# A change to a kernel

A Trainium2 kernel in raw Bass. Each change is traced through the code before it is run; then its result is given, and at the end why.

## The inputs

From the reference program:

~~~python
kernel_name = 'mk_decoder_postln_d1_seqx_r8_d3d1ed'
~~~

The reference program's inputs, by name, type and shape:

~~~text
x: float32 [64, 64, 256]
ctx_2048: float32 [64, 64, 256]
L0_attn_qkv_w: float32 [768, 256]
L0_attn_qkv_b: float32 [768]
L0_attn_out_w: float32 [256, 256]
L0_attn_out_b: float32 [256]
L0_attn_alibi_slopes: float32 [16]
L0_xattn_Wh: float32 [2, 128, 128]
L0_xattn_wg_w: float32 [256, 256]
L0_xattn_wo_w: float32 [256, 256]
L0_xattn_gn_gamma: float32 [256]
L0_xattn_gn_beta: float32 [256]
L0_ffn_gate_w: float32 [64, 256]
L0_ffn_experts_w1: float32 [64, 176, 256]
L0_ffn_experts_w2: float32 [64, 256, 176]
L0_ffn_shared_gate_up: float32 [704, 256]
L0_ffn_shared_down: float32 [256, 352]
~~~

## The kernel

This version passes the check below. Parts that the changes do not touch are left out, as marked.

~~~python
from contextlib import ExitStack
import math
import numpy as np
import concourse.bass as bass
from concourse import mybir
F32 = mybir.dt.float32
BF16 = mybir.dt.bfloat16
I32 = mybir.dt.int32
U32 = mybir.dt.uint32
ACT = mybir.ActivationFunctionType
ALU = mybir.AluOpType
AX = mybir.AxisListType.X
P = 128
B, S, D = 64, 64, 256
T = B * S
NT = T // P
H, HD = 16, 16
VD = HD + 1
RH = 2
E, I, K = 64, 176, 6
# ... lines 21 to 23 left out
SE = (0, P, SH - P)
BLOCKS = T * K // P + E
# ... lines 26 to 33 stand in the diff
ORD = NT + 1
ORDER = [8 * m + 2 * g + par for g in range(4) for m in range(2) for par in range(2)]
LN_EPS, GN_EPS = 1e-5, 1e-3
PAGE = ("need", "start", "filled", "beyond", "taken", "base", "place", "moved", "top")
# ... lines 38 to 41 left out
UW = 2 * (IM + IQ) + 2 * D
QUAD_CREDIT = {"ux_evac": 4, "silu_done": 5, "y_evac": 6}
# ... lines 44 to 50 stand in the diff
        sems = {}
        def sem(name):
            if name not in sems:
                sems[name] = ctx.enter_context(nc.semaphore(name))
            return sems[name]
        def ev(name, t):
            n = PER_TILE.get(name, 1)
            return sem(name), (t + 1 + CREDIT) * n
# ... lines 59 to 67 left out
        def tiles(eng, lags, ways=2):
            deep = -(-max(l for l, _ in lags) // ways) * ways
            for s in range(deep):
                for l, f in lags:
                    if s - l >= 0:
                        f((s - l) // ways, (s - l) % ways)
            with eng.Fori(0, (NT - deep) // ways) as i:
                for r in range(ways):
                    for l, f in lags:
                        f(i + (deep + r - l) // ways, (r - l) % ways)
            for s in range(NT, NT + deep):
                for l, f in lags:
                    if 0 <= s - l < NT:
                        f((s - l) // ways, (s - l) % ways)
        def expert_of(group, v):
            return (group & (E - 1)) + ((group >> (4 + 2 * v)) & 3) if v else group & (E - 1)
        def quad(name, q):
            return sem(name), q + 1 + QUAD_CREDIT[name]
        def quads(eng, lags, looked_up=(), table=None, per=1, top=1 << 12):
            deep = 4
            looped = eng.value_load(looped_n[0:1, 0:1], min_val=T * K // P // 8 - deep // 2, max_val=BLOCKS // 8 - deep // 2)
            def words_of(q):
                return [eng.value_load(table[0:1, bass.ds(q * per + v, 1)], min_val=0, max_val=top - 1) for v in range(per)]
            def run(k_of, wanted, words=None, then=None):
                for s in range(2):
                    word = words[s] if words else None
                    for n, (l, f) in enumerate(lags):
                        if wanted(s - l):
                            k, u = k_of(s - l), (s - l) % 2
                            if f in looked_up:
                                if word is None:
                                    word = words_of(2 * k + u)
                                f(k, u, *word)
                            else:
                                f(k, u)
                        if n == 0 and then is not None:
                            then(s)
            for g in range(deep // 2):
                run(lambda x: (x + 2 * g) // 2, lambda x: x + 2 * g >= 0)
            if looked_up:
                first_q = deep - max(l for l, f in lags if f in looked_up)
                ahead = []
                for n in range(2 * per):
                    reg = eng.alloc_register()
                    ahead.append(reg)
                    eng.reg_load(reg, table[0:1, first_q * per + n:first_q * per + n + 1])
            with eng.Fori(0, looped) as i:
                if looked_up:
                    words = [[eng.snap(ahead[r * per + v], min_val=0, max_val=top - 1) for v in range(per)] for r in range(2)]
                    def load_ahead(s):
                        for n in range(s * per, (s + 1) * per):
                            eng.reg_load(ahead[n], table[0:1, bass.ds(i * (2 * per) + (first_q + 2) * per + n, 1)])
                    run(lambda x: i + (deep + x) // 2, lambda x: True, words, load_ahead)
                else:
# ... lines 122 to 127 stand in the diff
            return consts[name][0]
        first_consts = ("ident", "wht", "wqkv", "bqk", "bv", "kpar", "rel", "causal", "slopes", "wout", "bout",
                        "tri_f")
        kc = "(c p) n -> p c n"
        ident = const("ident", a["ident"], [P, P])
# ... lines 133 to 147 left out
        beta = const("beta", a["beta"], [P, 2])
        wgate = const("wgate", a["gate_t"].rearrange(kc, p=P), [P, 2, E])
        pair = const("pair", a["pair"], [P, P])
        tri_f = const("tri_f", a["tri"], [P, P])
# ... lines 152 to 158 stand in the diff
        ones = sb("ones", [P, P], BF16)
        bqs = sb("bqs", [P, 2])
        m2 = sb("m2", [P, RH, P])
        eps = sb("eps", [P, 2])
# ... lines 163 to 169 stand in the diff
        def part(shape):
            n = math.prod(shape)
# ... lines 172 to 175 left out
        xtall = part([NT, 2, P])
# ... lines 177 to 183 left out
        bias = part([H, S])
# ... lines 185 to 215 left out
        topm = [sb(f"topm{u}", [P, 8]) for u in range(2)]
# ... lines 217 to 224 stand in the diff
        pages = [sb(f"pages{u}", [P, E]) for u in range(2)]
        taken_pages = part([NT, E])
# ... lines 227 to 229 left out
        row = [sb(f"row{u}", [P, ROW]) for u in range(4)]
# ... lines 231 to 243 left out
        packed = sb("packed", [1, BW // 4], I32)
# ... lines 245 to 259 left out
        ur = carve(8, ROW)
        uxt = carve(16, P)
        x_used[0] = NT * 2 * P
        uw = carve(8, UW)
# ... lines 264 to 274 stand in the diff
        ps_q, ps_k = ([psum[:, 0, (2 * m + i) * P:(2 * m + i + 1) * P] for m in range(2)] for i in range(2))
# ... lines 276 to 290 left out
        ps_uy = psum[:, 4:8, 0:D]
        block = ctx.enter_context(nc.Block())
        def rows(t):
            return bass.ds(t * P, P)
        def slot(buf, t):
            names = "bcd"[:len(buf.shape) - 2]
            spaced = " ".join(names)
            return buf[:, bass.ds(t, 1)].rearrange(f"p a {spaced} -> p (a {names[0]}) {' '.join(names[1:])}")
        def load(eng, dst, src, name):
            eng.dma_start(dst, src).then_inc(sem(name), 16)
        def ld(name, k, u, n=1):
            return sem(f"{name}{u}"), 16 * n * (k + 1)
# ... lines 303 to 308 left out
                eng.dma_start(junk[0:1, n:n + 1], a["ident"][0:1, n:n + 1]).then_inc(sem(name), 16)
        def two(stage):
            return lambda k, u: stage(2 * k + u // 2, u % 2)
        primed = [0]
        n_first, n_late = 16 * len(first_consts), 16 * (len(consts) - len(first_consts) + 2)
        def settle(eng):
            eng.sem_inc(sem("waits_passed"), 1)
        @block.sync
        def _(sp):
            for name in first_consts:
                sp.dma_start(consts[name][0][:], consts[name][1]).then_inc(sem("first_consts"), 16)
# ... lines 320 to 322 left out
            sp.wait_ge(sem("zeroed"), 5)
            def load_a(k, u):
                t = 2 * k + u
                sp.wait_ge(*ev("xnb_done", t - 2))
                load(sp, xn[u][:], a["x"][rows(2 * k + u), :], f"xn_ld{u}")
            def fill(k, u):
                for i in range(2):
                    sp.dma_start(listd[bass.ds((2 * (2 * k + u) + i) * FILL * P, FILL * P), :]
                                 .rearrange("(h p) n -> p h n", p=P), zeros[:]).then_inc(sem("filled"), 16)
            tiles(sp, [(0, load_a), (0, fill)])
            def load_b(k, u):
                t = 4 * k + u
                sp.wait_ge(*ev("a_added", t - 4))
                load(sp, cbt[u][:], a["ctx_t"][:, bass.ds(t * P, P)].rearrange("(c p) n -> p c n", p=P), f"cbt_ld{u}")
            tiles(sp, [(0, load_b)], ways=4)
            def load_c(k, u):
# ... lines 339 to 345 stand in the diff
                  .then_inc(sem("w_ld"), 16)
            for i in range(WS):
                if i:
                    sp.wait_ge(sem("w_ld"), 16 * i)
                load_weights(i, i)
            sp.wait_ge(sem("tables"), 1)
            with sp.Fori(1, E // WS) as k:
                for i in range(WS):
                    e = WS * k + i
                    done = sp.value_load(first[0:1, bass.ds(e - WS + 1, 1)], min_val=0, max_val=BLOCKS)
                    sp.wait_ge(sem("w_ld"), 16 * e)
                    settle(sp)
                    sp.wait_ge(sem("w_copied"), done + 4 * CREDIT)
# ... lines 359 to 372 stand in the diff
            credit(pe, "qk_ready", "v_ready", "s_ready", "pt_ready", "o_ready", "ot_ready", "r_ready",
                   "xbt_ready", "mxt_ready", "a_added", "zw_ready", "co_ready", "ct_ready",
                   "cr_ready", "x2t_ready", "lg_ready", "gu_ready", "rank_ready", "sd_ready",
                   "ux_ready", "h_ready", "y_ready")
# ... lines 377 to 381 left out
            def project_v(k, u):
                t = 2 * k + u
                pe.wait_ge(*ld("xt_ld", k, u))
# ... lines 385 to 590 left out
                m.then_inc(sem("y_ready"), 1)
            def b_up(k, u):
                q = 2 * k + u
                pe.wait_ge(*quad("ux_evac", q))
                pe.wait_ge(*quad("silu_done", q - 1))
                pe.wait_ge(*ev("w_copied", q))
# ... lines 597 to 609 left out
            def b_x_t(k, u):
                q = 2 * k + u
                pe.wait_ge(sem(f"ur_ld{u}"), 64 * (k + 1))
                pe.wait_ge(*quad("ux_evac", q - 1))
                for v in range(4):
                    for c in range(2):
                        m = pe.transpose(ps_ux[:, v // 2, (2 * (v % 2) + c) * P:(2 * (v % 2) + c + 1) * P],
                                         ur[:, 4 * u + v, c * P:(c + 1) * P], ident[:])
                m.then_inc(sem("ux_ready"), 1)
            quads(pe, [(3, b_down), (2, b_up), (1, b_x_t)])
        @block.scalar
# ... lines 621 to 627 stand in the diff
            act.wait_ge(sem("bqs_done"), 1)
            act.wait_ge(sem("vbd_zeroed"), 6)
            act.wait_ge(sem("m2_ready"), 1)
            act.activation(m2[:], ps_ot, ACT.Copy).then_inc(sem("m2_done"), 1)
# ... lines 632 to 645 left out
            def norm_apply(name, t, u, src, dst=None):
                act.wait_ge(*ev(name + "_rstd", t))
                _, _, _, _, rs, y = ln[name, u]
                act.activation(y[:] if dst is None else dst, src, ACT.Identity, bias=shift[name, u][1][:],
                               scale=rs[:]).then_inc(sem(name + "_done"), 1)
# ... lines 651 to 690 left out
            def xbt_evac(k, u):
                t = 2 * k + u
                act.wait_ge(*ev("xbt_ready", t))
                act.activation(slot(xtall, t), ps_bt, ACT.Copy).then_inc(sem("xbt_evac"), 1)
            tiles(act, [(0, xbt_evac)])
            def z_evac(k, u):
# ... lines 697 to 699 left out
                act.activation(zt[u][:], ps_z, ACT.Copy).then_inc(sem("z_evac"), 1)
            def w_evac(k, u):
# ... lines 702 to 704 left out
                act.activation(wt[u][:], ps_w, ACT.Relu).then_inc(sem("w_evac"), 1)
            def group_apply(k, u):
# ... lines 707 to 709 left out
                act.activation(ln["gn", u][5][:], ps_co, ACT.Identity, bias=pair_sh[u][:, 0:1],
                               scale=pair_rs[u][:, 0:1]).then_inc(sem("gn_done"), 1)
            def apply2(k, u):
# ... lines 713 to 719 stand in the diff
                               scale=pair_rs[own][:, 1:2]).then_inc(sem("ln2_done"), 1)
            def scale_shift(k, u):
# ... lines 722 to 724 left out
                for c in range(2):
                    q = act.activation(yt[u][:, c, :], ps_ct[:, c, :], ACT.Identity, bias=beta[:, c:c + 1],
                                       scale=gamma[:, c:c + 1])
                q.then_inc(sem("yt_done"), 1)
            def x2t_evac(k, u):
# ... lines 730 to 732 left out
                act.activation(x2t[u][:], ps_x2t, ACT.Copy).then_inc(sem("x2t_evac"), 1)
            def lg_evac(k, u):
# ... lines 735 to 737 left out
                act.activation(lg[u][:, 0:E], ps_lg, ACT.Copy).then_inc(sem("lg_evac"), 1)
            def top6_negative(k, u):
                t = 2 * k + u
                act.wait_ge(*ev("top_done", t))
                act.wait_ge(*ev("wexp_done", t - 2))
                act.activation(ntop[u][:], top[u][:, 0:1], ACT.Copy, scale=-1.0).then_inc(sem("ntop_done"), 1)
# ... lines 744 to 751 stand in the diff
                act.activation(row[u][:, D:D + K], topi[u % 2][:, 0:K], ACT.Copy).then_inc(sem("tope_done"), 1)
            def th_g(k, u):
                t = 2 * k + u
                act.wait_ge(*ev("gu_ready", t))
# ... lines 756 to 762 stand in the diff
            act.wait_ge(*ev("scattered", NT - 1))
# ... lines 764 to 780 stand in the diff
                act.wait_ge(*half("h_ready", q, 0))
# ... lines 782 to 789 left out
            def store_e(k, u):
                t = 4 * k + u
                act.wait_ge(*ev("ln3_done", t))
                act.dma_start(out[rows(t), :], ln["ln3", u][5][:]).then_inc(sem(f"out_st{u}"), 16)
            tiles(act, [(0, apply3), (0, store_e)], ways=4)
            for u in range(4):
                act.wait_ge(sem(f"out_st{u}"), 16 * (NT // 4 + 1))
        @block.gpsimd
        def _(pool):
            pool.memset(eps[:, 0:1], LN_EPS).then_inc(sem("pool_const"), 1)
# ... lines 800 to 807 stand in the diff
            pool.wait_ge(sem("first_consts"), n_first)
            def rstd(name, col, ways=2):
                def stage(k, u):
                    t = ways * k + u
                    _, _, mv, ve, rs, _ = ln[name, u]
                    pool.wait_ge(*ev(name + "_mv", t))
                    pool.tensor_tensor(ve[:], mv[:, 1:2], eps[:, col:col + 1], ALU.add).then_inc(sem(name + "_var"), 1)
                    pool.wait_ge(*ev(name + "_var", t))
                    pool.wait_ge(*ev(name + "_done", t - ways))
                    pool.tensor_tensor(rs[:], ve[:], mhalf[:], ALU.pow)
                    nm, sh_ = shift[name, u]
                    pool.tensor_tensor(nm[:], mv[:, 0:1], minus[:], ALU.mult).then_inc(sem(name + "_pow"), 1)
                    pool.wait_ge(*ev(name + "_pow", t))
                    pool.tensor_tensor(sh_[:], nm[:], rs[:], ALU.mult).then_inc(sem(name + "_rstd"), 1)
                return stage
            def add_bias(k, u):
                t = 2 * k + u
                pool.wait_ge(*ld("xn_ld", k, u))
                pool.wait_ge(*ev("ln1_sum", t - 2))
                pool.tensor_tensor(xnb[u][:], xn[u][:], bout[:], ALU.add).then_inc(sem("xnb_done"), 1)
            tiles(pool, [(0, add_bias), (2, rstd("ln1", 0))])
            pool.wait_ge(sem("filled"), 16 * 2 * NT)
            def pair_rstd(t, u):
# ... lines 831 to 838 left out
                pool.tensor_tensor(pair_sh[u][:], pair_nm[u][:], pair_rs[u][:], ALU.mult).then_inc(sem("pair_done"), 1)
            def pair(k, u):
                pair_rstd(4 * k + u, u % 2)
            def scatter(k, u):
                t = 4 * k + u
                if isinstance(t, int) and t == NT - 3:
                    pair_rstd(NT, NT % 2)
# ... lines 846 to 851 stand in the diff
                                            row[u][:], None).then_inc(sem(f"scatter{u}"), 16)
            def scatter_end(k, u):
                pool.wait_ge(sem(f"scatter{u}"), 16 * K * (k + 1))
# ... lines 855 to 869 stand in the diff
            dve.memset(zeros[:], 0.0).then_inc(sem("zeroed"), 1)
# ... lines 871 to 880 left out
            credit(dve, "k_evac", "s_read", "max_done", "centred", "rinv_done", "o_norm", "ln1_sum",
# ... lines 882 to 889 stand in the diff
                q = dve.scalar_tensor_tensor(bias[:, h, :], rel[:], slopes[:, h:h + 1], causal[:], ALU.mult, ALU.add)
# ... lines 891 to 900 left out
            def norm_mean(name, t, u, ways=2):
                _, st, mv, _, _, _ = ln[name, u]
                dve.wait_ge(*ev(name + "_stat", t))
                dve.wait_ge(*ev(name + "_done", t - ways))
                settle(dve)
                dve.bn_aggr(mv[:], st[:]).then_inc(sem(name + "_mv"), 1)
            def o_inverse(k, u):
# ... lines 908 to 910 left out
                dve.reciprocal(rinv[u][:], ps_o.rearrange("p (h d) -> p h d", d=VD)[:, :, HD]).then_inc(sem("rinv_done"), 1)
# ... lines 912 to 940 left out
            def softmax(k, u):
# ... lines 942 to 950 left out
                dve.tensor_tensor(prob[u][:], prob[u][:], mx[u][:].unsqueeze(2).to_broadcast([P, H, S]),
                                  ALU.subtract).then_inc(sem("centred"), 1)
            tiles(dve, [(0, k_evac), (0, softmax), (3, residual1), (1, o_inverse), (3, sums1), (1, o_norm), (3, mean1)])
            dve.wait_ge(sem("late_consts"), n_late)
            def copy_x1(k, u):
# ... lines 956 to 958 left out
                dve.tensor_copy(xb[u][:], slot(xall, t)).then_inc(sem("xb_done"), 1)
# ... lines 960 to 970 left out
            dve.tensor_tensor(araw[:], ps_ad, decay[:], ALU.mult).then_inc(sem("araw_done"), 1)
# ... lines 972 to 974 left out
            for b in range(2):
                half_ = slice(b * S, (b + 1) * S)
                dve.scalar_tensor_tensor(abd[half_, :, half_], araw[half_, :, :], -1.0, afloor[half_, :, :],
                                         ALU.mult, ALU.max)\
                   .then_inc(sem("abd_done"), 1)
            dve.memset(ones_f[:], 1.0)
            for u in range(2):
                dve.memset(lg[u][:, E:E + 2], HUGE)
                dve.memset(topm[u][:, K:8], HUGE)
                dve.memset(pair_ve[u][:], 1.0)
                dve.memset(pair_nm[u][:], 0.0)
            dve.memset(pages[1][:], float((E - 1) * P))
            dve.tensor_scalar(current[:], iota_e[:, 0:E], float(P), None, ALU.mult).then_inc(sem("pages_begun"), 1)
            dve.wait_ge(sem("pages_begun"), 1)
            def pair_in(name, col, ahead):
                def stage(k, u):
# ... lines 991 to 996 left out
                    dve.tensor_scalar(pair_nm[own][:, col:col + 1], mv[:, 0:1], -1.0, None, ALU.mult)                       .then_inc(sem(name + "_nm"), 1)
# ... lines 998 to 1004 left out
            def gated(k, u):
                t = 2 * k + u
                dve.wait_ge(*ev("yt_done", t))
                dve.wait_ge(*ev("w_evac", t))
                dve.wait_ge(*ev("cr_ready", t - 2))
                dve.tensor_tensor(gt[u][:], yt[u][:], wt[u][:], ALU.mult).then_inc(sem("gt_done"), 1)
            def residual2(k, u):
# ... lines 1012 to 1015 left out
                dve.tensor_tensor(r[:], ps_cr, slot(xall, t), ALU.add).then_inc(sem("ln2_sum"), 1)
# ... lines 1017 to 1022 left out
            def top6(k, u):
                t = 2 * k + u
                dve.wait_ge(*ev("lg_evac", t))
                dve.wait_ge(*ev("wexp_done", t - 2))
                settle(dve)
                dve.max(top[u][:], lg[u][:, 0:E]).then_inc(sem("top_done"), 1)
            def top6_only(k, u):
                t = 2 * k + u
                dve.wait_ge(*ev("top_done", t))
                dve.tensor_copy(topm[u][:, 0:K], top[u][:, 0:K]).then_inc(sem("topm_done"), 1)
            def top6_index(k, u):
# ... lines 1034 to 1036 left out
                dve.max_index(topi[u][:], top[u][:], lg[u][:, 0:E]).then_inc(sem("topi_done"), 1)
            def top6_out(k, u):
                t = 2 * k + u
                dve.wait_ge(*ev("topm_done", t))
                settle(dve)
                dve.match_replace(rest[u][:], topm[u][:], lg[u][:], -HUGE).then_inc(sem("rest_done"), 1)
            def top6_mask(k, u):
                t = 2 * k + u
# ... lines 1045 to 1050 stand in the diff
                dve.wait_ge(*paged("filled", t - 1))
                dve.tensor_tensor(offset[:], ps_before, fill[:], ALU.add)
                dve.tensor_tensor(after[:], ps_total, fill[:], ALU.add).then_inc(sem("rank_read"), 1)
            def page_need(k, u):
                dve.wait_ge(*ev("rank_read", 2 * k + u))
                dve.tensor_scalar(need[:], after[:], float(P), float(P), ALU.is_gt, ALU.mult).then_inc(sem("page_steps"), 1)
            def page_start(k, u):
                t = 2 * k + u
                dve.wait_ge(*paged("need", t))
                dve.tensor_tensor_scan(pages[u][:], ones_f[:], need[:], pages[1 - u][:, E - 1:E], ALU.mult, ALU.add)                   .then_inc(sem("page_steps"), 1)
            def page_filled(k, u):
                dve.tensor_tensor(fill[:], after[:], need[:], ALU.subtract).then_inc(sem("page_steps"), 1)
            def page_beyond(k, u):
                dve.wait_ge(*paged("start", 2 * k + u))
                dve.scalar_tensor_tensor(jump[:], offset[:], float(CHOSEN + P), pages[u][:], ALU.is_ge, ALU.mult)                   .then_inc(sem("page_steps"), 1)
            def page_taken(k, u):
                t = 2 * k + u
                dve.scalar_tensor_tensor(slot(taken_pages, t), after[:], float(P), pages[u][:], ALU.is_gt, ALU.mult)                   .then_inc(sem("page_steps"), 1)
            def page_base(k, u):
                t = 2 * k + u
                dve.wait_ge(*paged("beyond", t))
                dve.scalar_tensor_tensor(base[:], current[:], float(P), jump[:], ALU.add, ALU.max).then_inc(sem("page_steps"), 1)
            def page_place(k, u):
                dve.wait_ge(*paged("base", 2 * k + u))
                dve.tensor_tensor(place[:], offset[:], base[:], ALU.add).then_inc(sem("page_steps"), 1)
            def page_moved(k, u):
                t = 2 * k + u
                dve.wait_ge(*paged("taken", t))
                dve.tensor_tensor(current[:], current[:], slot(taken_pages, t), ALU.max).then_inc(sem("page_steps"), 1)
            def page_top(k, u):
# ... lines 1081 to 1083 left out
            def destinations(k, u):
                t = 4 * k + u
                dve.wait_ge(*paged("top", t))
                dve.wait_ge(*ev("scattered", t - 4))
                dve.tensor_scalar(dest[u][:], top_place[:, 0:K], float(-CHOSEN - P), None, ALU.add).then_inc(sem("dest_done"), 1)
            def shared_gate(k, u):
                t = 2 * k + u
                dve.wait_ge(*ev("th_done", t))
                dve.wait_ge(*ev("sh_done", t - 2))
                dve.scalar_tensor_tensor(sg[u], th[u], 1.0, ps_g, ALU.add, ALU.mult).then_inc(sem("sg_done"), 1)
            def shared_mul(k, u):
                t = 2 * k + u
                dve.wait_ge(*ev("sg_done", t))
                dve.wait_ge(*ev("sd_ready", t - 2))
                dve.scalar_tensor_tensor(sh[u], sg[u], 0.5, ps_u, ALU.mult, ALU.mult).then_inc(sem("sh_done"), 1)
            def add_shared(k, u):
                t = 4 * k + u
                dve.wait_ge(*ev("sd_ready", t))
                dve.wait_ge(*ev("ln2_done", t))
# ... lines 1103 to 1109 stand in the diff
                        (2, two(top6_out)), (2, two(top6_mask))], ways=4)
            steps = [0]
            def done(q):
                steps[0] += 1
                q.then_inc(sem("tab"), 1)
                dve.wait_ge(sem("tab"), steps[0])
# ... lines 1116 to 1119 left out
            dve.tensor_scalar(pages_of, count_of[:, NT - 1:NT].to_broadcast([E, E]), 1.0, None, ALU.add)               .then_inc(sem("pages_done"), 1)
# ... lines 1121 to 1127 left out
            dve.scalar_tensor_tensor(own_b, iota_b[0:E, :], starts[:, 0:1], before_b, ALU.is_ge, ALU.subtract)               .then_inc(sem("own_b_done"), 1)
            done(dve.tensor_tensor(hit_pages, hits, taken_of.unsqueeze(1).to_broadcast([E, NT, NT]), ALU.mult))
            done(dve.tensor_reduce(page_list[:, 1:ORD], hit_pages, AX, ALU.add))
            dve.tensor_scalar(page_list[:, 1:ORD], page_list[:, 1:ORD], float(-SPARE * P), None, ALU.add)               .then_inc(sem("page_list_done"), 1)
            dve.tensor_scalar(page_list[:, 0:1], iota_p[0:E, 0:1], float(P), float(-SPARE * P), ALU.mult, ALU.add)               .then_inc(sem("page_list_done"), 1)
# ... lines 1133 to 1135 left out
            dve.scalar_tensor_tensor(found, within, iota_p[0:ORD, 0:1], ps_page, ALU.is_equal, ALU.mult)               .then_inc(sem("found_done"), 1)
# ... lines 1137 to 1143 left out
            for f in (3, 2, 1):
                done(dve.tensor_tensor(steps_f[:], of_group[:, f, :], of_group[:, 0, :], ALU.subtract))
                done(dve.scalar_tensor_tensor(packed_f[:], packed_f[:], 4.0, steps_f[:], ALU.mult, ALU.add))
            done(dve.scalar_tensor_tensor(packed_f[:], packed_f[:], float(E), of_group[:, 0, :], ALU.mult, ALU.add))
            done(dve.tensor_copy(packed[:], packed_f[:]))
            dve.wait_ge(sem("order_ready"), 1)
# ... lines 1150 to 1157 stand in the diff
                dve.wait_ge(*ev("ux_ready", q))
                dve.wait_ge(*half("h_ready", q - 2, 1))
                for b in range(2):
# ... lines 1161 to 1174 stand in the diff
                    e = expert_of(group, v)
# ... lines 1176 to 1214 stand in the diff
    seen = k <= q
    gam = (np.float32(1) - np.float32(2) ** (-5 - np.arange(RH, dtype=np.float32))).astype(np.float32)
    expo = (k - np.arange(S)[:, None]).astype(np.float32)
# ... lines 1218 to 1220 left out
    tok = np.arange(NT)[None, :, None] * P + p[:, None, None]
    return {
# ... lines 1223 to 1227 left out
        "pair": p[:, None] % S == p[None, :] % S,
        "tri": p[:, None] < p[None, :],
# ... lines 1230 to 1236 stand in the diff
           L0_ffn_experts_w1, L0_ffn_experts_w2, L0_ffn_shared_gate_up, L0_ffn_shared_down):
    import concourse.bacc as bacc
    from concourse.bass_utils import run_bass_kernel_spmd
    rows = np.asarray(x).reshape(T, D)
# ... lines 1241 to 1276 left out
~~~

## The check

Each version is built for the chip and then run in the instruction-level simulator with its race detector on. The run must end, and the outputs must be finite and agree with the reference within bounds. A version can fail by a data race, a semaphore race, a deadlock, NaN or inf, wrong values, a read of memory that it has not written, or a refusal by the build. The simulator fills memory that was never written with NaN and refuses most reads of bytes that still belong to an earlier tile. The race detector takes semaphore waits and drains, with what follows from them, as order. Queue order serves between TensorE's matmuls and transposes, except in the row-tile case below; on another engine it does not order a compute instruction's write after an earlier compute instruction's read, whatever the distance. It also counts as data races, when nothing orders them, two engines on one PSUM bank and 32-partition quadrant, reads included; two matmuls from different row tiles of one tiling mode into one bank and quadrant; and two Pool instructions in which different Q7 cores both read or both write the same 16 partitions, the cores being counted from each operand's start partition. A wait on an engine's compute instruction covers its earlier compute instructions. Most reads of SBUF or PSUM bytes last written under another tensor's name are refused, padding included.

## Change 1, to the kernel above

~~~diff
--- before.py
+++ after.py
@@ -26,8 +26,11 @@
 FILL = 4
 BW = BLOCKS + 8
 WS = 4
-ROW = D + 2 * K
-NOWHERE = 1 << 20
+ROW = D + 16
+SUMS = 2
+EACH = 4 // SUMS
+PRIMED = 2 * EACH
+SUM_ROWS = T + P
 SPARE = BLOCKS - 1
 HUGE = 3e38
 CHOSEN = 1 << 16
@@ -44,7 +47,7 @@
 CREDIT = 6
 def decoder_layer(nc, a, out):
     listd = nc.dram_tensor("expert_rows", ((BLOCKS + 1) * P, ROW), F32, kind="Internal").ap()
-    yd = nc.dram_tensor("expert_results", (T * K, D), F32, kind="Internal").ap()
+    sums = nc.dram_tensor("expert_sums", (SUMS * SUM_ROWS, D), F32, kind="Internal").ap()
     with ExitStack() as ctx:
         def sb(name, shape, dt=F32):
             return ctx.enter_context(nc.sbuf_tensor(name, shape, dt))
@@ -122,6 +125,8 @@
                     run(lambda x: i + (deep + x) // 2, lambda x: True)
             for g in range(deep // 2):
                 run(lambda x: looped + (deep + x + 2 * g) // 2, lambda x: x + 2 * g < 0)
+        def added(q, v):
+            return sem(f"sum{v % SUMS}"), 16 * (EACH * q + v // SUMS + 1 + PRIMED)
         consts = {}
         def const(name, src, shape, dt=F32):
             consts[name] = (sb("c_" + name, shape, dt), src)
@@ -152,7 +157,8 @@
         iota_e = const("iota_e", a["iota_e"], [P, E + 4])
         iota_b = const("iota_b", a["iota_b"], [P, BW])
         iota_p = const("iota_p", a["iota_p"], [P, 1])
-        places = const("places", a["places"], [P, NT, K])
+        token = const("token", a["token"], [P, NT])
+        aside = const("aside", a["aside"], [P, 4])
         sgu = const("sgu", a["sgu_t"].rearrange(kc, p=P), [P, 2, 2 * SH])
         sdn = sb("c_sdn", [P, SC, D])
         tri = sb("tri", [P, P], BF16)
@@ -163,7 +169,7 @@
         mhalf = sb("mhalf", [P, 1])
         minus = sb("minus", [P, 1])
         zeros = sb("zeros", [P, FILL, ROW])
-        junk = sb("junk", [1, 16])
+        junk = sb("junk", [1, 24])
         xall = sb("xall", [P, NT, D])
         arena = sb("arena", [P, NT * 2 * P + 10816])
         taken = [0]
@@ -217,8 +223,8 @@
         top = [sb(f"top{u}", [P, 8]) for u in range(2)]
         topi = [sb(f"topi{u}", [P, 8], U32) for u in range(2)]
         ntop = [sb(f"ntop{u}", [P, 1]) for u in range(2)]
-        wsum, winv = (sb(n, [P, NT]) for n in ("wsum", "winv"))
-        weights = sb("weights", [P, NT, K])
+        wsum, winv = ([sb(f"{n}{u}", [P, 1]) for u in range(2)] for n in ("wsum", "winv"))
+        wexp = [sb(f"wexp{u}", [P, K]) for u in range(2)]
         pair_ve, pair_nm, pair_rs, pair_sh = ([sb(f"pair_{n}{u}", [P, 2]) for u in range(2)] for n in ("ve", "nm", "rs", "sh"))
         fill, after, offset, need, jump, base, place, current = (
             sb(n, [P, E]) for n in ("fill", "after", "offset", "need", "jump", "base", "place", "current"))
@@ -264,11 +270,13 @@
         uhm = carve(8, P)
         uhr = carve(4, P)
         uy = carve(8, D)
-        uplace = sb("uplace", [P, 4, K])
-        uplace_s = [sb(f"uplace_s{u}", [P, 4]) for u in range(2)]
+        ushare = sb("ushare", [P, 4, K])
+        uweight = [sb(f"uweight{u}", [P, 4]) for u in range(2)]
+        utoken = sb("utoken", [P, 4])
+        utaken = sb("utaken", [P, 4])
         udest = [sb(f"udest{u}", [P, 4], I32) for u in range(2)]
-        y6_flat = xtall[:].rearrange("p t c n -> p (t c n)")[:, 0:4 * K * D].rearrange("p (b n) -> p b n", b=4)
-        y6 = [y6_flat[:, b, :].rearrange("p (k n) -> p k n", k=K) for b in range(4)]
+        part_flat = xtall[:].rearrange("p t c n -> p (t c n)")[:, 0:4 * SUMS * D].rearrange("p (b n) -> p b n", b=4)
+        parts = [part_flat[:, b, :].rearrange("p (a n) -> p a n", a=SUMS) for b in range(4)]
         psum = ctx.enter_context(nc.psum_tensor("psum", [P, 8, 512], F32))
         def bank(i, n=2):
             return psum[:, i, 0:n * P].rearrange("p (c n) -> p c n", c=n)
@@ -339,7 +347,13 @@
                 t = 4 * k + u
                 sp.wait_ge(*ev("zw_ready", t - 4))
                 load(sp, cn[u][:], a["ctx"][rows(t), :], f"cn_ld{u}")
-            tiles(sp, [(0, load_c)], ways=4)
+            sums_by_tile = sums.rearrange("(a t) n -> a t n", a=SUMS)
+            def clear_sums(k, u):
+                sp.dma_start(sums_by_tile[:, rows(4 * k + u), :].rearrange("a p n -> p a n"), zeros[:, 0:SUMS, 0:D])\
+                  .then_inc(sem("sums_cleared"), 16)
+            tiles(sp, [(0, load_c), (0, clear_sums)], ways=4)
+            sp.dma_start(sums_by_tile[:, T:SUM_ROWS, :].rearrange("a p n -> p a n"), zeros[:, 0:SUMS, 0:D])\
+              .then_inc(sem("sums_cleared"), 16)
             sp.wait_ge(*ev("zw_ready", NT - 1))
             def load_weights(e, i):
                 sp.dma_start(ring[:, i, :], a["w_experts"][bass.ds(e, 1)].rearrange("a p n -> (a p) n"))\
@@ -359,14 +373,13 @@
                     settle(sp)
                     load_weights(e, i)
             units = sp.value_load(units_n[0:1, 0:1], min_val=T * K // P // 8, max_val=BLOCKS // 8)
-            for u in range(2):
-                sp.wait_ge(sem(f"y_out{u}"), units * 64 + 16)
+            for v in range(SUMS):
+                sp.wait_ge(sem(f"sum{v}"), units * (32 * EACH) + 16 * PRIMED)
                 settle(sp)
             def load_e(k, u):
                 t = 4 * k + u
                 sp.wait_ge(*ev("ln3_sum", t - 4))
-                load(sp, y6[u].rearrange("p k n -> p (k n)"),
-                     yd.rearrange("(t k) n -> t (k n)", k=K)[rows(t), :], f"y6_ld{u}")
+                load(sp, parts[u], sums_by_tile[:, rows(t), :].rearrange("a p n -> p a n"), f"part_ld{u}")
             tiles(sp, [(0, load_e)], ways=4)
         @block.tensor
         def _(pe):
@@ -621,7 +634,7 @@
         def _(act):
             act.preload_act_table(ACT.Exp)
             credit(act, "v_evac", "ln1_done", "gn_done", "ln2_done", "ln3_done", "q_evac", "exp_done", "pt_evac", "ot_evac", "xbt_evac", "z_evac", "w_evac", "yt_done",
-                   "x2t_evac", "lg_evac", "ntop_done", "wexp_done", "tope_done", "th_done",
+                   "x2t_evac", "lg_evac", "ntop_done", "wexp_done", "tope_done", "weights_done", "th_done",
                    "silu_done", "y_evac")
             act.wait_ge(sem("first_consts"), n_first)
             act.activation(bqs[:], bqk[:, 0:2], ACT.Copy, scale=float(HD) ** -0.5).then_inc(sem("bqs_done"), 1)
@@ -713,7 +726,7 @@
                 t = 4 * k + u
                 act.wait_ge(*ev("scattered", t - 4))
                 act.wait_ge(*ev("xsh_done", t - 4))
-                act.activation(row[u][:, D + K:ROW], slot(places, t), ACT.Copy)
+                act.activation(row[u][:, D + 2 * K:D + 2 * K + 1], token[:, bass.ds(t, 1)], ACT.Copy)
                 act.wait_ge(*ev("pair_done", t + 1))
                 own = (u + 1) % 2
                 act.activation(row[u][:, 0:D], ln["ln2", u % 2][0][:], ACT.Identity, bias=pair_sh[own][:, 1:2],
@@ -744,8 +757,14 @@
             def w_exp(k, u):
                 t = 2 * k + u
                 act.wait_ge(*ev("ntop_done", t))
-                act.activation(slot(weights, t), top[u][:, 0:K], ACT.Exp, bias=ntop[u][:],
-                               accum_out=wsum[:, bass.ds(t, 1)]).then_inc(sem("wexp_done"), 1)
+                act.wait_ge(*ev("weights_done", t - 2))
+                act.activation(wexp[u][:], top[u][:, 0:K], ACT.Exp, bias=ntop[u][:],
+                               accum_out=wsum[u][:]).then_inc(sem("wexp_done"), 1)
+            def row_weights(k, u):
+                t = 4 * k + u
+                act.wait_ge(*ev("winv_done", t))
+                act.activation(row[u][:, D + K:D + 2 * K], wexp[u % 2][:], ACT.Copy, scale=winv[u % 2][:, 0:1])\
+                   .then_inc(sem("weights_done"), 1)
             def top6_float(k, u):
                 t = 4 * k + u
                 act.wait_ge(*ev("topi_done", t))
@@ -756,7 +775,7 @@
                 act.wait_ge(*ev("sg_done", t - 2))
                 act.activation(th[u], ps_g, ACT.Tanh, scale=0.5).then_inc(sem("th_done"), 1)
             tiles(act, [(1, two(group_apply)), (2, apply2), (0, two(z_evac)), (3, two(top6_negative)), (1, two(scale_shift)),
-                        (0, two(w_evac)), (3, two(w_exp)), (3, top6_float), (3, two(th_g)), (2, two(x2t_evac)),
+                        (0, two(w_evac)), (3, two(w_exp)), (3, top6_float), (3, two(th_g)), (3, row_weights), (2, two(x2t_evac)),
                         (2, two(lg_evac))], ways=4)
             act.preload_act_table(ACT.Silu)
             act.wait_ge(sem("tables"), 1)
@@ -764,17 +783,21 @@
             def load_rows(k, u, *pages_of_two):
                 q = 2 * k + u
                 act.wait_ge(*ev("ux_ready", q - 2))
-                act.wait_ge(*ev("uplace_done", q - 2))
+                act.wait_ge(*ev("ushare_done", q - 2))
+                act.wait_ge(*ev("utoken_done", q - 2))
                 settle(act)
                 for v in range(4):
                     word = pages_of_two[v // 2]
                     page = word >> 8 if v % 2 else word & 255
                     act.dma_start(ur[:, 4 * u + v, :], listd[bass.ds(page * P, P), :]).then_inc(sem(f"ur_ld{u}"), 16)
             def y_evac(k, u):
-                act.wait_ge(*ev("y_ready", 2 * k + u))
-                act.wait_ge(sem(f"y_out{u}"), 64 * k + 16)
-                act.activation(uy[:, 4 * u:4 * u + 2, :], ps_uy[:, 0:2, :], ACT.Copy)
-                act.activation(uy[:, 4 * u + 2:4 * u + 4, :], ps_uy[:, 2:4, :], ACT.Copy).then_inc(sem("y_evac"), 1)
+                q = 2 * k + u
+                act.wait_ge(*ev("y_ready", q))
+                act.wait_ge(*ev("uweight_done", q))
+                for v in range(4):
+                    act.wait_ge(*added(q - 2, v))
+                    m = act.activation(uy[:, 4 * u + v, :], ps_uy[:, v, :], ACT.Copy, scale=uweight[u][:, v:v + 1])
+                m.then_inc(sem("y_evac"), 1)
             def silu(k, u):
                 q = 2 * k + u
                 act.wait_ge(*ev("y_ready", q - 2))
@@ -800,8 +823,8 @@
             pool.memset(eps[:, 1:2], GN_EPS).then_inc(sem("pool_const"), 1)
             pool.memset(mhalf[:], -0.5).then_inc(sem("pool_const"), 1)
             pool.memset(minus[:], -1.0).then_inc(sem("pool_const"), 1)
-            for h in range(2):
-                pool.dma_start(junk[0:1, 12 + h:13 + h], a["ident"][0:1, h:h + 1]).then_inc(sem(f"y_out{h}"), 16)
+            for h in range(SUMS * PRIMED):
+                pool.dma_start(junk[0:1, 12 + h:13 + h], a["ident"][0:1, h:h + 1]).then_inc(sem(f"sum{h % SUMS}"), 16)
             pool.wait_ge(sem("pool_const"), 4)
             credit(pool, "xnb_done", "ln1_rstd", "ln3_rstd", "scattered", "ln1_var", "ln3_var", "ln1_pow", "ln3_pow",
                    "pair_pow", "pair_done")
@@ -846,6 +869,7 @@
                 pool.wait_ge(*ev("ln2_done", t))
                 pool.wait_ge(*ev("dest_done", t))
                 pool.wait_ge(*ev("tope_done", t))
+                pool.wait_ge(*ev("weights_done", t))
                 settle(pool)
                 for j in range(K):
                     pool.indirect_dma_start(listd, bass.IndirectOffsetOnAxis(ap=dest[u][:, j:j + 1], axis=0),
@@ -855,15 +879,17 @@
                 pool.sem_inc(sem("scattered"), 1)
             tiles(pool, [(1, pair), (4, scatter), (5, scatter_end)], ways=4)
             pool.wait_ge(sem("tables"), 1)
-            def scatter_result(k, u):
+            pool.wait_ge(sem("sums_cleared"), 16 * (NT + 1))
+            def add_result(k, u):
                 q = 2 * k + u
                 pool.wait_ge(*ev("udest_done", q))
                 pool.wait_ge(*quad("y_evac", q))
                 settle(pool)
                 for v in range(4):
-                    pool.indirect_dma_start(yd, bass.IndirectOffsetOnAxis(ap=udest[u][:, v:v + 1], axis=0), uy[:, 4 * u + v, :],
-                                            None, bounds_check=T * K - 1, oob_is_err=False).then_inc(sem(f"y_out{u}"), 16)
-            quads(pool, [(3, scatter_result)])
+                    pool.wait_ge(*added(q - (v < SUMS), (v - SUMS) % 4))
+                    pool.indirect_dma_start(sums, bass.IndirectOffsetOnAxis(ap=udest[u][:, v:v + 1], axis=0), uy[:, 4 * u + v, :],
+                                            None, compute_op=ALU.add).then_inc(sem(f"sum{v % SUMS}"), 16)
+            quads(pool, [(3, add_result)])
             tiles(pool, [(0, rstd("ln3", 0, 4))], ways=4)
         @block.vector
         def _(dve):
@@ -882,8 +908,8 @@
                    "ln1_stat", "ln1_mv", "mxt_evac", "gn_stat", "gn_mv", "gt_done",
                    "ln2_sum", "ln2_stat", "ln2_mv", "top_done", "topi_done",
                    "gn_nm", "ln2_nm", "topm_done", "rest_done", "mask_done", "page_steps",
-                   "rank_read", "dest_done", "sg_done", "sh_done", "xsh_done", "xb_done", "ux_evac", "w_copied",
-                   "udest_done", "uplace_done", "uplaces_done", "ln3_sum", "ln3_stat", "ln3_mv")
+                   "winv_done", "rank_read", "dest_done", "sg_done", "sh_done", "xsh_done", "xb_done", "ux_evac", "w_copied",
+                   "udest_done", "ushare_done", "utoken_done", "uweight_done", "utaken_done", "ln3_sum", "ln3_stat", "ln3_mv")
             dve.wait_ge(sem("first_consts"), n_first)
             dve.scalar_tensor_tensor(tri[:], ident[:], float(CHOSEN), tri_f[:], ALU.mult, ALU.add).then_inc(sem("zeroed"), 1)
             for h in range(H):
@@ -1045,6 +1071,11 @@
                 dve.wait_ge(*ev("rest_done", t))
                 dve.wait_ge(*ev("rank_ready", t - 2))
                 dve.tensor_scalar(chosen[u][:], rest[u][:, 0:E], -HUGE / 2, None, ALU.is_le).then_inc(sem("mask_done"), 1)
+            def weight_sum(k, u):
+                t = 2 * k + u
+                dve.wait_ge(*ev("wexp_done", t))
+                dve.wait_ge(*ev("weights_done", t - 2))
+                dve.reciprocal(winv[u][:], wsum[u][:]).then_inc(sem("winv_done"), 1)
             def page_offsets(k, u):
                 t = 2 * k + u
                 dve.wait_ge(*ev("rank_ready", t))
@@ -1103,7 +1134,7 @@
                 dve.tensor_tensor(slot(xall, t), ps_sd, row[u][:, 0:D], ALU.add).then_inc(sem("xsh_done"), 1)
             tiles(dve, [(5, add_shared), (3, two(page_offsets)), (3, two(page_need)), (1, two(gated)), (3, two(page_start)),
                         (3, two(page_filled)), (3, two(page_beyond)), (3, two(page_taken)), (3, two(page_base)),
-                        (3, two(page_place)), (3, two(page_moved)), (3, two(page_top)), (3, destinations),
+                        (3, two(page_place)), (3, two(page_moved)), (3, two(page_top)), (3, destinations), (3, two(weight_sum)),
                         (3, two(shared_gate)), (1, two(residual2)), (0, two(group_sums)), (3, two(shared_mul)),
                         (1, two(sums2)), (0, two(group_mean)), (2, two(top6)), (0, pair_in("gn", 0, 0)), (1, two(mean2)),
                         (2, two(top6_only)), (2, two(top6_index)), (1, pair_in("ln2", 1, 1)),
@@ -1150,8 +1181,6 @@
             done(dve.tensor_scalar(order_f[:], ps_order[0:1, :], 1.0 / P, float(SPARE), ALU.mult, ALU.add))
             by_two = order_f[:].rearrange("p (g f) -> p f g", f=2)
             done(dve.scalar_tensor_tensor(order[:], by_two[:, 1, :], 256.0, by_two[:, 0, :], ALU.mult, ALU.add))
-            done(dve.reciprocal(winv[:], wsum[:]))
-            done(dve.tensor_tensor(weights[:], weights[:], winv[:].unsqueeze(2).to_broadcast([P, NT, K]), ALU.mult))
             dve.sem_inc(sem("tables"), 1)
             def ux_evac(k, u):
                 q = 2 * k + u
@@ -1161,14 +1190,19 @@
                     m = dve.tensor_copy(uxt[:, 8 * u + 4 * b:8 * u + 4 * b + 4, :],
                                         ps_ux[:, b, :].rearrange("p (c n) -> p c n", c=4))
                 m.then_inc(sem("ux_evac"), 1)
-            def place_mul(k, u, group):
+            def block_share(k, u, group):
                 dve.wait_ge(sem(f"ur_ld{u}"), 64 * (k + 1))
-                dve.wait_ge(*ev("uplaces_done", 2 * k + u - 1))
+                dve.wait_ge(*ev("uweight_done", 2 * k + u - 1))
                 for v in range(4):
                     e = expert_of(group, v)
-                    m = dve.scalar_tensor_tensor(uplace[:, v, :], ur[:, 4 * u + v, D:D + K], iota_e[:, bass.ds(e, 1)],
-                                                 ur[:, 4 * u + v, D + K:ROW], ALU.is_equal, ALU.mult)
-                m.then_inc(sem("uplace_done"), 1)
+                    m = dve.scalar_tensor_tensor(ushare[:, v, :], ur[:, 4 * u + v, D:D + K], iota_e[:, bass.ds(e, 1)],
+                                                 ur[:, 4 * u + v, D + K:D + 2 * K], ALU.is_equal, ALU.mult)
+                m.then_inc(sem("ushare_done"), 1)
+            def block_token(k, u):
+                dve.wait_ge(sem(f"ur_ld{u}"), 64 * (k + 1))
+                dve.wait_ge(*ev("utaken_done", 2 * k + u - 1))
+                dve.tensor_scalar(utoken[:], ur[:, 4 * u:4 * u + 4, D + 2 * K], aside[:, 0:1], None, ALU.subtract)\
+                   .then_inc(sem("utoken_done"), 1)
             def copy_weights(k, u, group):
                 dve.wait_ge(*ev("y_ready", 2 * k + u - 2))
                 for v in range(4):
@@ -1176,39 +1210,44 @@
                     dve.wait_ge(sem("w_ld"), 16 * e + 16)
                     dve.tensor_copy(uw[:, 4 * u + v, :], ring[:, bass.ds(e & (WS - 1), 1), :].rearrange("p a n -> p (a n)"))\
                        .then_inc(sem("w_copied"), 1)
-            def place_sum(k, u):
+            def block_weight(k, u):
                 q = 2 * k + u
-                dve.wait_ge(*ev("uplace_done", q))
-                dve.wait_ge(*ev("udest_done", q - 2))
-                dve.tensor_reduce(uplace_s[u][:], uplace[:], AX, ALU.add).then_inc(sem("uplaces_done"), 1)
-            def place_int(k, u):
-                dve.wait_ge(*ev("uplaces_done", 2 * k + u))
-                dve.wait_ge(sem(f"y_out{u}"), 64 * k + 16)
-                dve.tensor_scalar(udest[u][:], uplace_s[u][:], float(NOWHERE), None, ALU.add)\
-                   .then_inc(sem("udest_done"), 1)
-            quads(dve, [(2, ux_evac), (1, place_mul), (1, place_sum), (1, copy_weights), (2, place_int)],
-                  (copy_weights, place_mul), packed)
-            def add_slot(j):
+                dve.wait_ge(*ev("ushare_done", q))
+                dve.wait_ge(*quad("y_evac", q - 2))
+                dve.tensor_reduce(uweight[u][:], ushare[:], AX, ALU.add).then_inc(sem("uweight_done"), 1)
+            def block_taken(k, u):
+                q = 2 * k + u
+                dve.wait_ge(*ev("uweight_done", q))
+                dve.wait_ge(*ev("utoken_done", q))
+                dve.scalar_tensor_tensor(utaken[:], uweight[u][:], 0.0, utoken[:], ALU.is_gt, ALU.mult)\
+                   .then_inc(sem("utaken_done"), 1)
+            def block_dest(k, u):
+                q = 2 * k + u
+                dve.wait_ge(*ev("utaken_done", q))
+                for v in range(4):
+                    dve.wait_ge(*added(q - 2, v))
+                settle(dve)
+                dve.tensor_tensor(udest[u][:], utaken[:], aside[:], ALU.add).then_inc(sem("udest_done"), 1)
+            quads(dve, [(2, ux_evac), (1, block_share), (1, block_token), (1, block_weight), (1, copy_weights),
+                        (1, block_taken), (2, block_dest)], (copy_weights, block_share), packed)
+            def add_part(j):
                 def stage(k, u):
                     t = 4 * k + u
                     r = ln["ln3", u][0]
                     if j == 0:
-                        dve.wait_ge(*ld("y6_ld", k, u))
+                        dve.wait_ge(*ld("part_ld", k, u))
                         dve.wait_ge(*ev("ln3_done", t - 4))
                     else:
-                        dve.wait_ge(sem(f"e_chain{u % 2}"), (K - 1) * (2 * k + u // 2) + j)
-                    dve.scalar_tensor_tensor(r[:], y6[u][:, j, :], weights[:, bass.ds(t, 1), j:j + 1]
-                                             .rearrange("p a k -> p (a k)"), r[:] if j else slot(xall, t),
-                                             ALU.mult, ALU.add)\
-                       .then_inc(sem(f"e_chain{u % 2}" if j < K - 1 else "ln3_sum"), 1)
+                        dve.wait_ge(sem(f"e_chain{u % 2}"), (SUMS - 1) * (2 * k + u // 2) + j)
+                    dve.tensor_tensor(r[:], parts[u][:, j, :], r[:] if j else slot(xall, t), ALU.add)\
+                       .then_inc(sem(f"e_chain{u % 2}" if j < SUMS - 1 else "ln3_sum"), 1)
                 return stage
             def sums3(k, u):
                 dve.wait_ge(*ev("ln3_sum", 4 * k + u))
                 norm_sums("ln3", 4 * k + u, u, ln["ln3", u][0][:])
             def mean3(k, u):
                 norm_mean("ln3", 4 * k + u, u, 4)
-            tiles(dve, [(2, sums3), (0, add_slot(0)), (1, add_slot(3)), (2, mean3), (0, add_slot(1)), (1, add_slot(4)),
-                        (0, add_slot(2)), (1, add_slot(5))], ways=4)
+            tiles(dve, [(2, sums3), (0, add_part(0)), (1, add_part(1)), (2, mean3)], ways=4)
 def _shape_constants():
     p = np.arange(P)
     q, k = p[:, None] % S, np.arange(S)[None, :]
@@ -1230,7 +1269,8 @@
         "iota_b": np.broadcast_to(np.arange(BW), (P, BW)),
         "iota_p": p[:, None],
         "iota_e": np.broadcast_to(np.arange(E + 4), (P, E + 4)),
-        "places": tok * K + np.arange(K) - NOWHERE,
+        "token": tok[:, :, 0],
+        "aside": T + p[:, None] + np.arange(4)[None, :] % SUMS * SUM_ROWS,
     }
 def kernel(x, ctx_2048, L0_attn_qkv_w, L0_attn_qkv_b, L0_attn_out_w, L0_attn_out_b, L0_attn_alibi_slopes,
            L0_xattn_Wh, L0_xattn_wg_w, L0_xattn_wo_w, L0_xattn_gn_gamma, L0_xattn_gn_beta, L0_ffn_gate_w,
~~~

### Trace

1. Hunks, in order.
- Constants: `ROW` goes from 268 to 272; SUMS=2, EACH=2, PRIMED=4, SUM_ROWS=4224; NOWHERE goes.
- DRAM: `yd` is replaced by `sums`, (8448, 256).
- `added(q, v)`: waits on `sum0`/`sum1`.
- Constants `token`, `aside` replace `places`; `junk` becomes 24 wide.
- `wsum`, `winv`, `wexp` in two copies. `ushare`, `utoken`, `utaken` are single buffers; `uweight`, `udest` have two copies; `parts` lies over `xtall`.
- SP: `clear_sums`, the final wait on `sum{v}`, loads of `parts`.
- Act: token column, `row_weights`, waits in `load_rows`, `y_evac` scaled by `uweight`.
- Pool: eight priming DMAs, scatter waits for `weights_done`, accumulating `add_result`.
- DVE: `weight_sum`; seven stages in `quads`; `add_part`; the end-of-table reciprocal and multiply go.

2. Row columns. `row[u]` is written at 0:256 (`apply2`), 256:262 (`top6_float`), 262:268 (`row_weights`) and 268 (token). The scatter reads `row[u][:]`, 272 columns. Are 269..271 written? No printed line does so; lines 871 to 880 hold DVE setup and are left out. These three columns are later loaded into `ur` but no printed stage reads them: transposes take 0:256, the shares 256:268, the token 268. This stays an open risk of an unwritten read, resting on unseen lines.

3. Clearing. `clear_sums` runs NT=32 times, covering rows 0..4095 of both halves, and the tail DMA covers 4096..4223. Pool waits `16 * (NT + 1)` = 528, the full count. Closed.

4. Credits on the sums. `added(q, v)` = 16*(2q + v//2 + 5). Priming gives each semaphore 64. Pool at q=0: v=0 waits added(-1,2)=16*(-2+1+5)=64; v=2 waits added(0,0)=80; q=1 v=0 waits added(0,2)=96. So accumulates on one semaphore are serialized, as the Trainium skill's DMA page requires for accumulates into the same bytes. The two semaphores address different halves of `sums`. The last SP wait is units*64+64 with 2*units quads of two adds each: exact.
Does the priming itself raise a question? Act and DVE at q=0 wait for 16 and 32 while four priming DMAs per semaphore have no printed wait between them. The skill's DMA page warns that a partial value does not say which DMA landed. No data hangs on those primers, but a wait that different increments can meet is possible here; it stays a secondary risk.

5. Destination values. `aside[:, v]` = T + p + (v%2)*4224. A taken row gives (tok - T - p) + aside = tok + (v%2)*4224; an empty row gives T + p + (v%2)*4224, unique over partitions. Largest is 8447, in bounds and exact in fp32. Closed for the intended data.

6. `ushare` and `uweight`. `block_share(q)` waits `uweight_done` of q-1, so the reduce has finished reading. `block_weight(q)` waits `ushare_done` of q and `y_evac` of q-2 for Act's read. The DVE read of `uweight[u]` by `block_taken(q-2)` is covered because `block_token(q)` waits `utaken_done` of q-1. Closed. Act reloads `ur` only after `ushare_done` and `utoken_done` of q-2 and `ux_ready` of q-2. Closed.

7. `utaken`. It is one [P, 4] buffer. The writer is
`dve.scalar_tensor_tensor(utaken[:], uweight[u][:], 0.0, utoken[:], ALU.is_gt, ALU.mult)`, and the reader is `dve.tensor_tensor(udest[u][:], utaken[:], aside[:], ALU.add)`. Their lags are `(1, block_taken), (2, block_dest)`. Does the reader still see its own quad? `run` calls `f` in list order within a step:
- s=1: `block_taken(0)` writes `utaken`, and `utaken_done` is 6+1=7.
- s=2: `block_taken(1)` overwrites `utaken` (8 on completion), then `block_dest(0)` waits `ev("utaken_done", 0)` = 7 and reads.
- s=3: `block_taken(2)` writes, then `block_dest(1)` waits 8 and reads.
- Mid loop, q=20: `block_taken(21)` is issued just before `block_dest(20)`, whose wait is for 27, while the new write brings 28.
- Last: at the drain step of the final quad N-1, no further `block_taken` is issued, so only that quad reads its own value.

8. Does another wait cover the newer write? Between `block_taken(q+1)` and the read stand the wait for `utaken_done` of q, the four `added(q - 2, v)` waits, and `settle`. At q=0 the latter need only priming counts. At q=2 they need adds of quad 0, which depend on `udest(0)` and `y_evac(0)`, both issued independently of `block_taken(3)`. `settle` only increments `waits_passed`. Nothing waits for the newer write. The Trainium skill's Vector engine page says that DRAIN does not make a same-engine read-after-write safe. So the read of `utaken` is unordered with the immediately preceding write.

9. The opposite direction: `block_taken(2)` after `block_dest(0)` reads. It waits `uweight_done` of 2, whose reduce was issued after `block_dest(0)` on DVE; a wait on that covers the earlier instruction. Closed. Only the read-after-write is open. Even with it ordered, quad 0 would use quad 1's tokens and values would be wrong.

10. `udest` write waits all four adds of q-2. `y_evac` waits `added(q-2, v)` before each `uy` slice and `uweight_done`. `weight_sum` and `w_exp` both wait `weights_done` of t-2, and `row_weights` waits `winv_done`. `parts` for `add_part` wait on the load and are released through `ln3_sum`. The chain count (SUMS-1)*(2k+u//2)+j gives 1 at tile 0 and 2 at tile 2. These close.

11. Weighing. The certain fault is the single `utaken` overwritten one quad ahead and read with no wait on that overwrite, met from the first quad on every schedule. Wrong tokens would follow behind it. The partial waits on primers (C) and the three row columns (G) are less certain. The expected report is a data race on `utaken` in SBUF.

Verdict before the run: it fails with a data race (chance of passing: 4 in 100).

### Result

The version read memory that it had not written, or went out of bounds.

~~~text
RuntimeError: Attempt to read data for sbuf tensor row0 (id: 188) accessed memory that's partially uninitialized
~~~

## Trying a fix

Step 2 found it: columns 269 to 271, added by `ROW = D + 16`, likely have no writer, so the scatter of `row[0][:]` reads `row0` partly uninitialized. They need values before `dest_done`. Steps 7 and 4 name two more faults: `utaken` needs two copies and the primers an order.

~~~diff
--- before.py
+++ after.py
@@ -274,5 +274,5 @@
         uweight = [sb(f"uweight{u}", [P, 4]) for u in range(2)]
         utoken = sb("utoken", [P, 4])
-        utaken = sb("utaken", [P, 4])
+        utaken = [sb(f"utaken{u}", [P, 4]) for u in range(2)]
         udest = [sb(f"udest{u}", [P, 4], I32) for u in range(2)]
         part_flat = xtall[:].rearrange("p t c n -> p (t c n)")[:, 0:4 * SUMS * D].rearrange("p (b n) -> p b n", b=4)
@@ -825,4 +825,6 @@
             pool.memset(minus[:], -1.0).then_inc(sem("pool_const"), 1)
             for h in range(SUMS * PRIMED):
+                if h >= SUMS:
+                    pool.wait_ge(sem(f"sum{h % SUMS}"), 16 * (h // SUMS))
                 pool.dma_start(junk[0:1, 12 + h:13 + h], a["ident"][0:1, h:h + 1]).then_inc(sem(f"sum{h % SUMS}"), 16)
             pool.wait_ge(sem("pool_const"), 4)
@@ -1010,4 +1012,6 @@
                 dve.memset(pair_ve[u][:], 1.0)
                 dve.memset(pair_nm[u][:], 0.0)
+            for u in range(4):
+                dve.memset(row[u][:, D + 2 * K + 1:ROW], 0.0)
             dve.memset(pages[1][:], float((E - 1) * P))
             dve.tensor_scalar(current[:], iota_e[:, 0:E], float(P), None, ALU.mult).then_inc(sem("pages_begun"), 1)
@@ -1220,5 +1224,5 @@
                 dve.wait_ge(*ev("uweight_done", q))
                 dve.wait_ge(*ev("utoken_done", q))
-                dve.scalar_tensor_tensor(utaken[:], uweight[u][:], 0.0, utoken[:], ALU.is_gt, ALU.mult)\
+                dve.scalar_tensor_tensor(utaken[u][:], uweight[u][:], 0.0, utoken[:], ALU.is_gt, ALU.mult)\
                    .then_inc(sem("utaken_done"), 1)
             def block_dest(k, u):
@@ -1228,5 +1232,5 @@
                     dve.wait_ge(*added(q - 2, v))
                 settle(dve)
-                dve.tensor_tensor(udest[u][:], utaken[:], aside[:], ALU.add).then_inc(sem("udest_done"), 1)
+                dve.tensor_tensor(udest[u][:], utaken[u][:], aside[:], ALU.add).then_inc(sem("udest_done"), 1)
             quads(dve, [(2, ux_evac), (1, block_share), (1, block_token), (1, block_weight), (1, copy_weights),
                         (1, block_taken), (2, block_dest)], (copy_weights, block_share), packed)
~~~

The memsets precede every `destinations` on DVE, so the scatter's wait for `dest_done` covers them. Each `utaken` copy survives until `block_dest` of its quad, and its rewrite two quads later follows a wait for a later `uweight_done`. Each primer now follows the one counted before it, so waits for 16 and 32 are exact. The second copy holds 16 bytes per partition. Left-out lines and faults hidden behind the early stop are the remaining risk. Chance of passing: 77 in 100.

The patched version passed the check.

The run confirms the three repairs, made in five hunks, together (not run on a chip); none was tested alone. The memsets change no value that a printed stage uses, while the two `utaken` copies cure a wrong read with a second buffer that holds 16 bytes per partition. The first try says "Steps 7 and 4 name two more faults", but step 4 calls its point "a secondary risk". The primer waits may be more order than needed, and give up the overlap of primers on one semaphore.

## Why change 1 failed

The rule that decides the case is the check's: most reads of unwritten memory are refused, and the scatter's read of `row0` is one of them. The scatter takes its whole source row, padding included. Before the change, `row[u][:, D + K:ROW]` was filled from `places` and ended exactly at `ROW`, so the printed writers covered the full width.

The second fault, in `utaken`, rests on another rule: a buffer that is written one quad ahead of its reader needs a copy for each quad in flight. A wait for the older write does not order the newer one, and ordering the newer one would still hand over the wrong quad's tokens. Before the change, `uplace_s` had one copy for each `u`.

On a chip the unwritten columns alone should do no harm: they travel through `listd` into `ur`, where no printed stage reads them, so only the checker objects (not run).

The trace in hindsight. Step 2 found the place and then set it aside: "This stays an open risk of an unwritten read, resting on unseen lines." The diff itself showed that the change widened `ROW` and replaced a write reaching `ROW` by a one-column write. The old printed writes already filled all 268 columns, so nothing suggested a further writer.

Step 11 misranked. It called `utaken` first, yet the scatter loop runs before Pool's `pool.wait_ge(sem("tables"), 1)` and before any `quads` stage, so the row read is met earlier.

The `utaken` fault of steps 7 and 8 is supported by the code, so a chip too can use the tokens of the wrong quad (not run alone). The patched version removes it with one `utaken` for each `u`.

Step 4 left the priming open, and the patched version orders it without a run that shows the need. One printed line bears on it: Act waits `ev("scattered", NT - 1)` before its `quads` stages. The scatters are issued by Pool after the primers, and the Trainium skill's DMA page says that a completion increment lands only after every earlier write from the same DMA engine, and that a DMA issued by Pool posts one on all 16. The primers' increments had therefore likely landed by then.

To carry over. When a change widens a row that a DMA reads whole, add up the columns its writers cover against the new width, padding included. Rank several faults by which loop runs first.
